# A change to a kernel

A Trainium2 kernel in raw Bass. Each change is traced through the code before it is run; then its result is given, and at the end why.

## The inputs

The reference program's inputs, by name, type and shape:

~~~text
L0_attn_x: float32 [2, 1024, 128]
L0_attn_W_q: float32 [128, 128]
L0_attn_W_k: float32 [128, 128]
L0_attn_W_v: float32 [128, 128]
L0_attn_W_o: float32 [128, 128]
L0_ffn_ln_gamma: float32 [128]
L0_ffn_ln_beta: float32 [128]
L0_ffn_fc1_q: int32 [128, 512]
L0_ffn_fc1_scales: float32 [1, 512]
L0_ffn_fc1_bias: float32 [512]
L0_ffn_fc2_q: int32 [512, 128]
L0_ffn_fc2_scales: float32 [4, 128]
L0_ffn_fc2_bias: float32 [128]
L1_attn_ln_gamma: float32 [128]
L1_attn_ln_beta: float32 [128]
L1_attn_Wq: float32 [128, 128]
L1_attn_bq: float32 [128]
L1_attn_Wk: float32 [128, 128]
L1_attn_bk: float32 [128]
L1_attn_Wv: float32 [128, 128]
L1_attn_bv: float32 [128]
L1_attn_Wo: float32 [128, 128]
L1_attn_bo: float32 [128]
L1_attn_mu: float32 [1, 1, 1, 1]
L1_ffn_w_gate: int32 [384, 128]
L1_ffn_w_up: int32 [384, 128]
L1_ffn_w_down: int32 [128, 384]
L2_attn_norm1_g: float32 [128]
L2_attn_norm1_b: float32 [128]
L2_attn_qkv_w: float32 [384, 128]
L2_attn_proj_w: float32 [128, 128]
L2_attn_proj_b: float32 [128]
L2_attn_norm2_g: float32 [128]
L2_attn_norm2_b: float32 [128]
L2_attn_fc1_w: float32 [512, 128]
L2_attn_fc1_b: float32 [512]
L2_attn_fc2_w: float32 [128, 512]
L2_attn_fc2_b: float32 [128]
L2_ffn_gate_w: float32 [16, 128]
L2_ffn_gate_bias: float32 [16]
L2_ffn_gate_proj: float32 [16, 176, 128]
L2_ffn_up_proj: float32 [16, 176, 128]
L2_ffn_down_proj: float32 [16, 128, 176]
L2_ffn_shared_gate_w: float32 [352, 128]
L2_ffn_shared_up_w: float32 [352, 128]
L2_ffn_shared_down_w: float32 [128, 352]
L3_attn_Wq: float32 [128, 128]
L3_attn_bq: float32 [128]
L3_attn_Wk: float32 [128, 128]
L3_attn_bk: float32 [128]
L3_attn_Wv: float32 [128, 128]
L3_attn_bv: float32 [128]
L3_attn_Wo: float32 [128, 128]
L3_attn_bo: float32 [128]
L3_ffn_Wr: float32 [128, 8]
L3_ffn_br: float32 [8]
L3_ffn_W1: float32 [8, 128, 512]
L3_ffn_b1: float32 [8, 512]
L3_ffn_W2: float32 [8, 512, 128]
L3_ffn_b2: float32 [8, 128]
~~~

## The kernel

This version passes the check below. Parts that the changes do not touch are left out, as marked.

~~~python
import concourse.bass as bass
from concourse import mybir
from contextlib import ExitStack
F32 = mybir.dt.float32
BF16 = mybir.dt.bfloat16
F32R = mybir.dt.float32r
I32 = mybir.dt.int32
ALU = mybir.AluOpType
ACT = mybir.ActivationFunctionType
AX = mybir.AxisListType
P = 128
D = 128
B = 2
S = 1024
TOK = B * S
NT = TOK // P
CH = 512
NC = TOK // CH
# ... lines 19 to 51 left out
def sandwich(nc, x, w, cols, rows, rope, fc1q, fc2q, s2row, l1int, l2fc, r2w, r2b, moe2,
             r3b, moe3a, moe3b, consts, out):
    ctx = ExitStack()
    with ctx:
# ... lines 56 to 85 left out
        identb = sb("identb", [P, P], BF16)
        masks = sb("masks", [P, 2 * 2 * P + P // 2], BF16)
# ... lines 88 to 96 left out
        PS = ctx.enter_context(nc.psum_tensor("PS", [P, 8 * CH], F32))
        def bank(i, a=0, b=CH):
            return PS[:, i * CH + a:i * CH + b]
# ... lines 100 to 168 left out
        class Edge:
# ... lines 170 to 178 left out
            def count(self, c, counted):
                return sum(counted(edges[n]) for n, k in ORDER[:ORDER.index((self.name, c)) + 1])
            def n_y(self, c):
                return self.count(c, lambda e: e.norm_y)
            def n_x(self, c):
                return self.count(c, lambda e: e.turn)
            def n_keep(self, c):
                return self.count(c, lambda e: e.keep)
# ... lines 187 to 244 left out
        def dve_edge(dve, own, e, before=lambda c: None):
# ... lines 246 to 326 left out
        A = {}
# ... lines 328 to 330 left out
        COMMON = "proj qf rope part0 res part1 part2 vt vall q_wr ld0 ld1 vg o_sb aT aTs "
# ... lines 332 to 370 left out
        def act_values(act, L, c):
# ... lines 372 to 374 left out
            act.activation(dst[:, c // QH, :, k0:k0 + TPC, :],
                           bank(4 + c).rearrange("p (k g e) -> p g k e", k=TPC, g=HG), ACT.Copy)\
               .then_inc(A[L, "vall"], 1)
# ... lines 378 to 525 left out
        MAXES = [(0, 0), (6, 1), (2, 0), (7, 1), (6, 0), (5, 0), (5, 1), (4, 1), (4, 0), (7, 0), (3, 0), (1, 0)]
        NMAX = 2 * len(MAXES)
        LEAD = 10
        RING0 = (4, 5, 7)
        MASKQ = [masks[:, P * i:P * i + P] for i in range(2)]
        MASKK = [masks[:, 2 * P + P * i:2 * P + P * i + P] for i in range(2)]
        EYE64 = masks[:, 4 * P:4 * P + P // 2]
# ... lines 533 to 549 left out
        def pe_max(pe, slots, m):
            g, u = divmod(m, NMAX)
# ... lines 552 to 573 left out
        def dve_max(dve, slots, m):
            g, u = divmod(m, NMAX)
# ... lines 576 to 584 left out
            if u == NMAX - 1:
# ... lines 586 to 597 left out
        def pe_max_turn(pe, slots, g):
# ... lines 599 to 601 left out
            pe.transpose(PS[:, slot(k, 0):slot(k, 0) + CH].bitcast(BF16)[0:NROW, 0:P],
                         NB[g % 2][:, :, :].rearrange("p t n -> p (t n)"), identb[:, :]).then_inc(A[0, "a_mm"], 1)
# ... lines 604 to 651 left out
            cut = q0 + (CH - q0) // 2 if kt and CH - q0 > 2 * P else CH
            a, b = ((q0, cut), (cut, CH))[part]
            if part == 0:
                pe.wait_ge(A[0, "b_exp"], HG * (t + 1))
                if kt == 0:
                    if g or qh:
                        pe.wait_ge(A[0, "o_sb"], QH * g + qh)
                    pe.wait_ge(A[0, "vg"], g + 1)
            if a == b:
                return
            last = s + 1 in HALF
            for h in range(HG):
                ins = pe.matmul(PS[32 * h:32 * h + VC, 6 * CH + a:6 * CH + b], Vg[g % 2][:, kt, h, :],
                                PB[t % 3][:, h, a:b], start=kt == 0, stop=last and b == CH)
            if b == CH:
                ins.then_inc(A[0, "pv"], 1)
        def act_out0(act, n):
            g, qh = divmod(n, QH)
            act.wait_ge(A[0, "pv"], NSTEP * g + HALF[qh])
            if n:
                act.wait_ge(A[0, "rope"], 2 * NC + n)
            act.activation(OS[:, :], bank(6), ACT.Copy).then_inc(A[0, "o_sb"], 1)
        def pe_out0(pe, slots, n):
            k = slots.take()
            pe_slot_free(pe, k)
            pe.wait_ge(A[0, "o_sb"], n + 1)
            for i in range(TPC):
                ins = pe.transpose(PS[:, slot(k, 0) + i * P:slot(k, 0) + i * P + P], OS[:, i * P:i * P + P],
                                   ident[:, :])
            ins.then_inc(A[0, "a_mm"], 1)
        def dve_out0(dve, slots, n):
            k = slots.take()
            dve.wait_ge(A[0, "a_mm"], k + 1)
            dve.wait_ge(A[0, "a_red"], k)
            v = PS[:, slot(k, 0):slot(k, 0) + CH].rearrange("p (i h e) -> p i h e", i=TPC, h=HG)
            dve.reciprocal(R4[:, :, :], v[:, :, :, HD]).then_inc(A[0, "rope"], 1)
            dve.wait_ge(A[0, "rope"], 2 * NC + n + 1)
            dve.tensor_tensor(group_place(n // QH, n % QH), v[:, :, :, 0:HD],
                              R4[:, :, :].unsqueeze(3).broadcast_to([P, TPC, HG, HD]), ALU.mult)\
               .then_inc(A[0, "a_red"], 1)
        def turn_due(m):
            g, u = divmod(m, NMAX)
            return g - 1 if u == 1 and 1 <= g <= NG else None
        def out_due(g, s):
            if s == 6:
                return QH * g
            return QH * g - 1 if s == 2 and g else None
        def pe_beside_attend0(pe, slots, g, s):
            if (g, s) == (6, 9):
                pe.wait_ge(A[0, "a_red"], slots.n)
                pe_turn_out(pe, 0, 0, 1)
            if (g, s) == (6, 10):
                pe_turn_out(pe, 0, 1, 3)
            if (g, s) == (7, 0):
                pe_out_y(pe, 0, 0, "o0", None, 1)
            if (g, s) == (7, 1):
                pe_out_y(pe, 0, 1, "o0", None, 3)
            if (g, s) == (7, 8):
                pe_turn_x(pe, edges[1], 0)
            if (g, s) == (7, 9):
                pe_turn_x(pe, edges[1], 1)
        def dve_beside_attend0(dve, own, g, s):
            e = edges[1]
            if g == 6 and s in (10, 11):
                c = s - 10
                dve.wait_ge(A[0, "aT"], c + 1)
                dve.tensor_copy(chunk(hT, c), bank(2 * c + 1)).then_inc(A[0, "aTs"], 1)
            if (g, s) == (7, 0):
                dve.wait_ge(c_in, 48)
                dve_mu_rows(dve, own)
            if g == 7 and s in (1, 2):
                dve_y(dve, own, e, s - 1)
            if g == 7 and s in (3, 5):
                dve_x(dve, own, e, s // 5)
            if (g, s) == (7, 7):
                dve_dequant0(dve)
            if g == 7 and s in (9, 10):
                c = s - 9
                dve.wait_ge(xt_ready, e.n_x(c))
                dve.tensor_scalar(chunk(hT, c), bank(e.t_at[c]), e.scale, e.bias, ALU.mult, ALU.add).then_inc(h_ready, 1)
# ... lines 732 to 737 stand in the diff
                pe_max(pe, slots, m)
                if turn_due(m) is not None:
# ... lines 740 to 745 stand in the diff
                    m = NMAX * (g + 1) + LEAD + 2 * s
                    if s == 0:
                        pe.wait_ge(A[0, "vall"], NC)
                        pe.wait_ge(A[0, f"m_ld{g % 3}"], 32 * (g // 3 + 1))
                    pe_scores(pe, g, s, 0)
                    unit(m)
                    if t:
                        pe_weighted(pe, t - 1, 0)
                    pe_scores(pe, g, s, 1)
                    unit(m + 1)
                    if t:
                        pe_weighted(pe, t - 1, 1)
                    if out_due(g, s) is not None:
                        pe_out0(pe, slots, out_due(g, s))
                    pe_beside_attend0(pe, slots, g, s)
            pe_weighted(pe, NSTEP * NG - 1, 0)
            pe_weighted(pe, NSTEP * NG - 1, 1)
            pe_out0(pe, slots, QH * NG - 1)
        def dve_attend0(dve, own):
            slots = Slots()
            def unit(m):
                dve_max(dve, slots, m)
                if turn_due(m) is not None:
                    dve_max_rows(dve, slots, turn_due(m))
            for m in range(NMAX + LEAD):
                unit(m)
            for g in range(NG):
                for s in range(NSTEP):
                    m = NMAX * (g + 1) + LEAD + 2 * s
                    unit(m)
                    unit(m + 1)
                    if out_due(g, s) is not None:
                        dve_out0(dve, slots, out_due(g, s))
                    dve_beside_attend0(dve, own, g, s)
            dve_out0(dve, slots, QH * NG - 1)
        def act_attend0(act):
            for g in range(NG):
                for s in range(NSTEP):
                    act_weights(act, g, s)
                    if s == 0 and g:
                        act_out0(act, QH * g - 1)
                    if s == TPC:
                        act_out0(act, QH * g)
            act_out0(act, QH * NG - 1)
        def sp_load0(sp, g):
            if g >= 3:
                sp.wait_ge(A[0, "b_mm"], HG * NSTEP * (g - 2))
            sp_load_group(sp, 0, Q0[g % 3], K0[g % 3], g, g % 3)
        def sp_attend0(sp):
            sp_stack_first(sp, 0, [(c, part) for c in range(QH) for part in range(3)])
            sp.wait_ge(A[0, "ones"], 1)
            sp_load0(sp, 0)
            sp.wait_ge(A[0, "ld0"], LD)
            for g in range(1, 3):
                sp_load0(sp, g)
            sp_stack_second(sp, 0)
            sp_max_rows(sp, 0)
            for g in range(NG):
                if g + 1 < NG:
                    sp_max_rows(sp, g + 1)
                if g + 3 < NG:
                    sp_load0(sp, g + 3)
        def pool_attend0(pool):
            for g in range(NG):
                if g:
                    pool.wait_ge(A[0, "pv"], NSTEP * (g - 1))
                pool_group_values(pool, 0, g, g % 2)
        GRP = 3
        NTILE = -(-HG * KT // GRP)
        RING = 5
        WEIGHT_AT = (5, 7, 9, 11, 13, 15, 17, 19)
        WEIGHT_LATE = (6, 7, 9, 11, 13, 15, 17, 19)
        OUT_AT = 21
        EX = arena(0, HG * KT * CH)
        GR = [arena(HG * KT * CH + GRP * CH * i, GRP * CH) for i in range(RING)]
        def tile_range(j):
            return GRP * j, min(HG * KT, GRP * j + GRP)
        def ex_tile(j):
            a, b = tile_range(j)
            return EX[:, a * CH:b * CH]
# ... lines 826 to 864 left out
        def pe_keep_clock(pe, g, count):
            for a in range(count):
                pe.matmul(bank(6), identb[:, :], QS[g % 2][:, a % 2, 0:CH], start=True, stop=True)
# ... lines 868 to 1254 left out
        def pe_first_between(pe):
# ... lines 1256 to 1259 left out
            pe.wait_ge(A[0, "a_red"], NG * (NMAX + 1 + QH))
# ... lines 1261 to 2548 left out
        def _(sp):
# ... lines 2550 to 2557 left out
            sp.dma_start(masks[:, :], consts.bitcast(BF16)).then_inc(c_in, 16)
# ... lines 2559 to 2572 left out
        def _(pool):
            pool.memset(ident[:, :], 0.0).then_inc(p_own, 1)
            pool.memset(identb[:, :], 0.0).then_inc(p_own, 1)
# ... lines 2576 to 2579 left out
            for m in (ident, identb):
# ... lines 2581 to 2593 left out
            pool.wait_ge(A[0, "vall"], NC)
# ... lines 2595 to 2599 left out
            pool.wait_ge(A[1, "vall"], NC)
# ... lines 2601 to 2607 left out
        def _(pe):
# ... lines 2609 to 2613 left out
            pe.wait_ge(A[1, "vall"], NC)
# ... lines 2615 to 2737 left out
~~~

## The check

Each version is built for the chip and then run in the instruction-level simulator with its race detector on. The run must end, and the outputs must be finite and agree with the reference within bounds. A version can fail by a data race, a semaphore race, a deadlock, NaN or inf, wrong values, a read of memory that it has not written, or a refusal by the build. The simulator fills memory that was never written with NaN and refuses most reads of bytes that still belong to an earlier tile.

## Change 1, to the kernel above

~~~diff
--- before.py
+++ after.py
@@ -732,6 +732,9 @@
             if (g, s) == (7, 11):
                 dve_keep(dve, own, e, 0)
                 dve_keep(dve, own, e, 1)
+        def pe_keep_clock0(pe, count):
+            for a in range(count):
+                pe.matmul(bank(6), identb[:, :], masks[:, 0:CH], start=True, stop=True)
         def pe_attend0(pe):
             slots = Slots()
             def unit(m):
@@ -740,6 +743,9 @@
                     pe_max_turn(pe, slots, turn_due(m))
             for m in range(NMAX + LEAD):
                 unit(m)
+                if m >= NMAX // 2:
+                    pe.wait_ge(A[0, "vall"], NC)
+                    pe_keep_clock0(pe, 2)
             for g in range(NG):
                 for s in range(NSTEP):
                     t = NSTEP * g + s
~~~

### Trace

1. The diff, hunk by hunk.
   - Hunk 1 adds `pe_keep_clock0(pe, count)`. It issues `count` matmuls with output `bank(6)`, stationary `identb[:, :]`, moving `masks[:, 0:CH]`, `start=True, stop=True`, and no increment.
   - Hunk 2 adds, in the lead loop of `pe_attend0`, a wait on `A[0, "vall"]` for `NC` and two such matmuls whenever `m >= NMAX // 2`. No allocation, tag or increment is added.

2. Trip counts. `MAXES` holds 12 pairs, so `NMAX` = 24; `LEAD` = 10. The loop runs m = 0..33. At m = 0 and 11 nothing new happens. At m = 12 the first wait and two matmuls come; at m = 33 the last two. That is 22 trips and 44 matmuls. `NC` = 2048/512 = 4, so each wait is for 4.

3. Operand legality. `identb` is [128, 128] BF16. `masks` has 2·2·128 + 64 = 576 columns, and `0:512` stays inside. It covers `MASKQ` and `MASKK` and stops before `EYE64`, which starts at 512. Both operands are BF16 in SBUF. The output is 128 partitions by 512 FP32 in PSUM, exactly one bank. The matmul is legal.

4. Does anyone still read bank 6 when the first filler writes it? `act_values` reads `bank(4 + c)` and then does `.then_inc(A[L, "vall"], 1)`. For c = 0..3 these are banks 4, 5, 6, 7. Bank 6 is c = 2, whose increment is the third. The wait for 4 covers all four reads, and the increments sit on the ACT instructions themselves, which the Trainium skill's PSUM page names as the completion signal. This reader is closed.

5. Do the max units share bank 6? `RING0 = (4, 5, 7)` leaves it out, and `pe_max_turn` and `pe_out0` write through `slot(k, 0)`. The body of `slot` is left out; DVE's reads of the maxima likely belong to other banks.

6. The next user of bank 6 is `pe_weighted`, which writes `PS[32 * h:32 * h + VC, 6 * CH + a:6 * CH + b]`. Its first call comes at t = 1, on the same PE queue, after all 44 fillers. For g = 0, qh = 0 it takes no `o_sb` wait. The Trainium skill's TensorE page states that matmuls start and complete in program order, so the filler lands first. Row tiles do not differ: fillers and weighted matmuls both contract over 128 partitions.

7. Could filler values survive into a sum? `start=kt == 0` makes the first weighted matmul clear the written bits and overwrite its own outputs; the filler's set bits do not matter there. Where a split leaves part 1 to a later matmul at kt 0, that one also has `start`, so it overwrites too.

8. `act_out0` copies all 128 partitions of `bank(6)`, including rows that `VC` may not cover. Those rows formerly held value projections and now hold mask values. `pe_out0` transposes them through `ident`. The masks serve as on-chip constants, with `EYE64` an identity, and nothing printed makes them non-finite. DVE takes `0:HD` and column `HD` of each head, so the extra rows are dropped if they lie past `HD`.

9. Are `masks` and `identb` written before m = 12? `masks` comes by DMA with `c_in` += 16; `identb` by Pool, its memset to 0 with `p_own`. The waits of PE on them are in left-out lines (2609–2613 and `pe_max`). The printed names show `MASKQ`, `MASKK` and `EYE64` defined beside `pe_max`, and `identb` as PE's transpose identity at m = 25. An earlier use at m = 12 leaves `identb` the less evident of the two; the deciding line is left out.

10. Can the earlier wait deadlock? Formerly PE waited for `vall` 4 at g = 0, s = 0, after m = 33. Now it waits after m = 12. A cycle needs ACT's fourth value copy to depend on PE units 13..33. `act_values` reads projections in banks 4..7, and the ring's slots reuse 4, 5 and 7, so the values must leave those banks before the third slot is written. By m = 12 the ring has been round several times. `act_attend0` follows and has no place in the max units. No cycle forms.

11. Semaphore safety: `vall` is incremented only by in-order ACT copies, and 4 is the level already waited for by PE and Pool. No new meaning arises.

12. Forecast. The riskiest new access is the first write to bank 6; `pe.wait_ge(A[0, "vall"], NC)` closes it against ACT, and PE order closes it against `pe_weighted`. What stays open is the unseen ordering of `identb` and `masks`. A pass is expected.

Verdict before the run: it passes the check (chance of passing: 83 in 100).

### Result

The version passed the check. It also gave the right result on a Trainium2 chip.

## Why change 1 passed

A near version failed with a data race:

~~~text
PsumBankConflict: PSUM bank conflict (core 0): PE WRITE(PS) and the earlier Activation READ(PS) both use PSUM bank 6, partitions 0-31, and nothing orders them: the earlier instruction is Activation instruction #39 and engine PE is only synchronized with Activation instructions through #28.
Prior Instruction I-10823 : ACT Activation wait:S[L0_vt]>=3 out=[dt.float32@XH_set+1024:[[2048, 128], [256, 4], [1, 128]]] in=[dt.float32@PS_set+3072:[[4096, 128], [32, 4], [128, 4], [1, 32]], 0, 1, 0] func=ActivationFunctionType.Copy  update:S[L0_vall]++1
[cut]
~~~

From that version to this one:

~~~diff
--- before.py
+++ after.py
@@ -745,4 +745,5 @@
                 unit(m)
                 if m >= NMAX // 2:
+                    pe.wait_ge(A[0, "vall"], NC)
                     pe_keep_clock0(pe, 2)
             for g in range(NG):
~~~

The fillers are the first PE writes to bank 6 after the value projections, and ACT may still be reading that bank. `act_values` copies `bank(4 + c)` and adds one to `vall`, so bank 6 is c = 2, the third increment. `pe.wait_ge(A[0, "vall"], NC)` waits for 2048/512 = 4 and covers that read.

The near version lacks only this line. Its message names PE writing PS bank 6 against ACT instruction #39, an `Activation` Copy from `PS_set+3072` (6 · 512) with `wait:S[L0_vt]>=3` and `update:S[L0_vall]++1`: the c = 2 copy. PE was synchronized with ACT only through #28. The PE instruction is not named, but it must be a filler: the kernel before the change passes, and fillers are all that the near version adds to it. The older wait at `s == 0` comes after the lead loop, too late for the fillers.

The rule, from the message and the PSUM page, is that two engines' accesses to one bank and quadrant must be ordered. Afterwards `pe_weighted` writes bank 6 from the same PE queue, and the TensorE page has matmuls complete in program order; its kt = 0 matmul has `start`, so it overwrites the filler.

The trace in hindsight. The forecast was right. Step 4 decided it, and the near version's message confirms it.

Step 7 is false in "a split leaves part 1 to a later matmul at kt 0": `cut` is `CH` when `kt` is 0, so part 1 has `a == b` and returns.

Step 10 is false in its ground that the values "must leave those banks before the third slot is written". In the near version PE, already past m = 12, was synchronized only through #28, so no earlier max unit had waited for the c = 2 copy, nor for a later one. "By m = 12 the ring has been round several times" falls with it: a max unit that wrote bank 7 would have had to wait for the c = 3 copy, so by then banks 4, 5 and 7 had not been gone round even once. The body of `slot` is left out; that no deadlock forms is shown by the passing run.

Steps 5, 8 and 9 rested partly on left-out lines, and so did step 6 on the contraction over 128 partitions. The result settles the doubt over `identb` and `masks`.

To carry over. When filler matmuls are moved ahead of a wait and write a PSUM bank that another engine drains, check that PE is synchronized with that drain before the first filler; waits tied to other banks need not cover it.
